# A change to a kernel

A Trainium2 kernel in raw Bass. Each change is traced through the code before it is run; then its result is given, and at the end why.

## The inputs

From the reference program:

~~~python
kernel_name = 'mk_vit_tower_cls_d1_tok_img768_r4_0d3323'
~~~

The reference program's inputs, by name, type and shape:

~~~text
x: float32 [16, 128, 128, 3]
cls_tok: float32 [1, 1, 192]
L0_tok_W: float32 [768, 192]
L0_tok_b: float32 [192]
L0_attn_w_qkv: float32 [192, 768]
L0_attn_temp: float32 [12, 1]
L0_attn_w_out: float32 [768, 192]
L0_attn_b_out: float32 [192]
L0_ffn_ln1_g: float32 [192]
L0_ffn_ln1_b: float32 [192]
L0_ffn_W1: float32 [768, 192]
L0_ffn_b1: float32 [768]
L0_ffn_ln2_g: float32 [768]
L0_ffn_ln2_b: float32 [768]
L0_ffn_W2: float32 [192, 768]
L0_ffn_b2: float32 [192]
L0_ffn_sparsity: float32 []
~~~

## The kernel

This version passes the check below. Parts that the changes do not touch are left out, as marked.

~~~python
from contextlib import ExitStack
import numpy as np
import concourse.bass as bass
from concourse import mybir
from concourse.alu_op_type import AluOpType as ALU
ACT = mybir.ActivationFunctionType
AX = mybir.AxisListType
F32 = mybir.dt.float32
BF16 = mybir.dt.bfloat16
I32 = mybir.dt.int32
F16 = mybir.dt.float16
U16 = mybir.dt.uint16
P = 128
BATCH = 16
PATCHES = 64
SEQ = PATCHES + 1
D = 192
HALF = D // 2
HID = 768
C = HID // P
HEADS = 12
IPT = P // PATCHES
TILES = BATCH // IPT
EPS = 1e-5
N_W = HID * D
WCOLS = N_W // P
HI_ROUNDS = 15
LO_ROUNDS = 16
ROUNDS = HI_ROUNDS + LO_ROUNDS
# ... lines 30 to 38 stand in the diff
LAST_ROUNDS = len(ATTN_PLAN) - 1
PROJECT_0 = 2
# ... lines 41 to 44 left out
def vit_block(nc, x_t, cls_tok, tok_w, rows3, w_qkv, temp_cols, w_out, ln1_gb, w1_flat, w1_t, b1,
              ln2_gb, w2_t, sparsity, head_cols, rows_ident, out):
    ctx = ExitStack()
    with ctx:
        def sb(name, shape, dt=F32):
            return ctx.enter_context(nc.sbuf_tensor(name, shape, dt))
        def pb(name, shape, dt=F32):
            return ctx.enter_context(nc.psum_tensor(name, shape, dt))
        def sem(name):
            return ctx.enter_context(nc.semaphore(name))
# ... lines 55 to 65 left out
        ri_sb = sb("ri_sb", [P, C + 1, P])
        hrows_sb = ri_sb[:, 0:C, :]
# ... lines 68 to 75 stand in the diff
        hn = sb("hn", [P, 2, D])
        hT_all = sb("hT_all", [HALF, 2, TILES * P + 1])
# ... lines 78 to 91 left out
        sp = sb("sp", [P, 2, 2])
# ... lines 93 to 111 left out
        w1t_sb = sb("w1t_sb", [HALF, 2, HID])
        w1neg = sb("w1neg", [HALF, 2, HID], BF16)
# ... lines 114 to 120 stand in the diff
        cg = sb("cg", [P, D])
# ... lines 122 to 127 left out
        gsum = sb("gsum", [P, 2, P + BATCH])
# ... lines 129 to 156 stand in the diff
        ps_l = pb("ps_l", [P, 512])
        ps_o = pb("ps_o", [P, 512])
        ps_t = pb("ps_t", [P, 512])
# ... lines 160 to 171 stand in the diff
        b1_in = sem("b1_in")
        ffn_in = sem("ffn_in")
        memsets = sem("memsets")
        ones_set = sem("ones_set")
# ... lines 176 to 227 left out
        ms_step = sem("ms_step")
        fin_step = sem("fin_step")
        stored = [sem("stored_even"), sem("stored_odd")]
        abs_done = sem("abs_done")
        halves_ready = sem("halves_ready")
        q_step = sem("q_step")
        cand_ready = sem("cand_ready")
        mask_ready = sem("mask_ready")
        part_done = sem("part_done")
# ... lines 237 to 243 stand in the diff
        next_ready = sem("next_ready")
        next_all = sem("next_all")
        tern_step = sem("tern_step")
        scale_ready = sem("scale_ready")
        gb_ready = sem("gb_ready")
        w2g_ready = sem("w2g_ready")
        bet_ready = sem("bet_ready")
# ... lines 251 to 257 stand in the diff
        NJ = len(JOBS)
        starts = [EARLY + TILES + sum(map(len, ATTN_PLAN[:i])) for i in range(len(ATTN_PLAN))]
        rounds_of = {i: {place: starts[i] + k for k, place in enumerate(places)}
                     for i, places in enumerate(ATTN_PLAN)}
        block = ctx.enter_context(nc.Block())
        def job(i):
            t, col, n = JOBS[i]
            return t, CLS_WITH if t == CLS else t, col, n, h1c[:] if t == CLS else h1[:, t, :]
# ... lines 266 to 269 left out
        def hid_half(i):
            return slice(i * HID // 2, (i + 1) * HID // 2)
        def stores_before(i, j):
            return sum(1 if t == CLS else IPT for t, _, _ in JOBS[i:j:2])
# ... lines 274 to 280 stand in the diff
            for t in range(2, TILES):
                sp.dma_start(x_sb[:, t], x_t[t]).then_inc(x_in[t], 16)
                if t == 3:
# ... lines 284 to 289 stand in the diff
            sp.wait_ge(b1_step, 5)
            for j in range(3):
                sp.dma_start(w1q[HALF + j:HALF + j + 1, 1, :], b1_parts[:, j, :]).then_inc(b1_in_w1q, 16)
            for i, (t, _, n) in enumerate(JOBS):
                sp.wait_ge(fin_step, 2 * (i + 1))
                if t == CLS:
                    sp.dma_start(out[:, 0, :], fin[0:n, i % 2, :]).then_inc(stored[i % 2], 16)
                else:
                    for b in range(IPT):
                        sp.dma_start(out[IPT * t + b, 1:SEQ, :],
                                     fin[PATCHES * b:PATCHES * (b + 1), i % 2, :]).then_inc(stored[i % 2], 16)
            for i in range(2):
                sp.wait_ge(stored[i], 16 * stores_before(i, NJ))
        def turn_bank(f):
            return ps_t if f % 2 == 0 else ps_b[:, 0, :]
        def embed_bank(t):
            return (ps_o, ps_b[:, 1, :], ps_l)[t % 3]
        def ffn_turn_bank(j):
            return ps_c if j % 2 == 0 else ps_l
        def hidden_bank(j):
            return ps_w if j % 2 == 0 else ps_b
        def contract_bank(j):
# ... lines 312 to 335 stand in the diff
                    if t == 0:
# ... lines 337 to 341 left out
                for k in ks:
                    last = nc.tensor.matmul(dst, x_sb[:, t, k, :], tokw_sb[:, k, :],
                                            start=(k == 0), stop=(k == C - 1))
                if ks[-1] == C - 1:
                    last.then_inc(tok_done, 1)
            def turn_hn(f):
# ... lines 348 to 351 left out
                for k in range(2):
                    last = nc.tensor.transpose(turn_bank(f)[0:HALF, k * P:k * P + n],
                                               hn[0:n, f % 2, k * HALF:(k + 1) * HALF], ident[0:n, 0:n])
                last.then_inc(hn_turned, 1)
            def project(t, cs):
# ... lines 357 to 364 left out
                for c in cs:
                    for k in range(2):
                        last = nc.tensor.matmul(ps_w[:, c // 3, (c % 3) * n:(c % 3 + 1) * n],
                                                wqkv_sb[:, k, c * P:(c + 1) * P], hT_all[:, k, at:at + n],
                                                start=(k == 0), stop=(k == 1))
                if cs[-1] == C - 1:
                    last.then_inc(w_done, 1)
            def logits(t):
# ... lines 373 to 377 left out
                for b in range(IPT):
                    for c in range(C):
                        j = 2 * (c % 3) + b
                        g = 32 * (c % 4)
                        last = nc.tensor.matmul(ps_l[g:g + 32, b * SEQ:(b + 1) * SEQ],
                                                invm[:, (c // 3) * 6 + j, :], wsq[:, t % 2, c // 3, j, :],
                                                start=(c < 4), stop=(c + 4 >= C), tile_position=(0, g))
                last.then_inc(logits_done, 1)
            def spread(t, cs):
# ... lines 387 to 393 left out
                for c in cs:
                    last = nc.tensor.matmul(ps_b[:, c // 3, (c % 3) * 2 * (SEQ + 1):(c % 3 + 1) * 2 * (SEQ + 1)],
                                            hrows_sb[:, c, :], pi[:, :, :].rearrange("h b n -> h (b n)"),
                                            start=True, stop=True)
                if cs[-1] == C - 1:
                    last.then_inc(spread_done, 1)
            def combine(t, cs):
# ... lines 401 to 406 left out
                for c in cs:
                    last = nc.tensor.matmul(ps_o[:, 0:D], oT[:, t % 2, c, :], wout_sb[:, c, :],
                                            start=(c == 0), stop=(c == C - 1))
                if cs[-1] == C - 1:
                    last.then_inc(out_done, 1)
            def combine_cls():
                pe.wait_ge(ocls_ready, TILES)
                pe.wait_ge(h1_ready, TILES)
                for c in range(C):
                    last = nc.tensor.matmul(ps_o[0:BATCH, 0:D], ocls[:, c, :], wout_sb[:, c, :],
                                            start=(c == 0), stop=(c == C - 1))
                last.then_inc(out_done, 1)
            def beta_row():
                pe.wait_ge(tern_step, 6)
                pe.wait_ge(bet_ready, 1)
                for c in range(C):
                    nc.tensor.matmul(ps_t[:, 0:D], bet_b[:, c, :], w2q[:, c, :], start=(c == 0), stop=(c == C - 1))
            def column_sums():
                pe.wait_ge(w2g_ready, C)
                for c in range(C):
                    last = nc.tensor.matmul(ps_t[:, D:2 * D], ones[:], w2g[:, c, 0:D],
# ... lines 428 to 438 stand in the diff
                    pe.wait_ge(gb_ready, 2)
# ... lines 440 to 446 left out
                for k in range(2):
                    at = 128 + k * width(t)
                    last = nc.tensor.transpose(bank[0:HALF, at:at + P], yn[:, t % 2, k * HALF:(k + 1) * HALF], ident)
                    if t == CLS_WITH:
                        last = nc.tensor.transpose(bank[0:HALF, at + P:at + P + BATCH],
                                                   ync[:, k * HALF:(k + 1) * HALF], ident[0:BATCH, 0:BATCH])
                last.then_inc(yn_turned, 1)
            def hidden(t):
# ... lines 455 to 467 left out
                for c in range(C):
                    if t == 0 and c == C // 2:
                        pe.wait_ge(tern_step, 4)
                    for k in range(2):
                        for j in range(3):
                            rows = HALF + 3 if k == 1 and j == 0 else HALF
                            last = nc.tensor.matmul(hidden_bank(t)[:, c // 3, (c % 3) * n:(c % 3 + 1) * n],
# ... lines 475 to 477 left out
                last.then_inc(hid_done, 1)
            def contract(i):
# ... lines 480 to 490 left out
                                     start=(c == 0), stop=(c == C - 1))
# ... lines 492 to 498 stand in the diff
                embed(1, range(3 * r, 3 * r + 3))
                total(r)
            pe.wait_ge(consts_in, 16)
            for t in range(TILES):
# ... lines 503 to 508 left out
                elif t == TILES - 1:
                    project(1, range(0, 4))
                count(EARLY + t)
                turn_hn(t)
                total(EARLY + t)
# ... lines 514 to 516 left out
            for s in range(TILES):
# ... lines 518 to 526 stand in the diff
                    project(s + 1, range(1, 2))
# ... lines 528 to 537 left out
                if s == LAST_ROUNDS + 1:
                    count(ROUNDS, both=True)
# ... lines 540 to 587 left out
        @block.scalar
# ... lines 589 to 609 stand in the diff
                if f == 0:
                    nc.scalar.copy(hT_all[:, :, P:P + 1], src[:, :, 0:1]).then_inc(hT_ready, 1)
                else:
                    at = (f - 1) * P + (f > 1)
                    nc.scalar.copy(hT_all[:, :, at:at + P], src).then_inc(hT_ready, 1)
            def w_parts(t):
                if t == 0:
                    for b in range(IPT):
                        src = ps_w[:, :, 0:3 * (P + 1)].rearrange("p k (c n) -> p k c n", n=P + 1)
                        yield (src[:, :, :, b * PATCHES:(b + 1) * PATCHES],
                               lambda buf, b=b: buf[:, 0].rearrange("p k (c b) n -> p k c b n", b=IPT)
                               [:, :, :, b, 0:PATCHES])
                else:
                    yield (ps_w[:, :, 0:3 * P].rearrange("p k (j n) -> p k j n", n=PATCHES),
                           lambda buf: buf[:, t % 2, :, :, 0:PATCHES])
            def square_w(t):
# ... lines 626 to 629 left out
                for src, at in w_parts(t):
                    last = nc.scalar.activation(at(wsq), src, ACT.Square)
                last.then_inc(wsq_ready, 1)
            def copy_w(t):
                if t >= 2:
                    act.wait_ge(wp_ready, t - 1)
                for src, at in w_parts(t):
                    last = nc.scalar.copy(at(w_s), src)
                last.then_inc(w_copied, 1)
            def exps(t):
                act.wait_ge(nmx_ready, t + 1)
                for b in range(IPT):
                    nc.scalar.activation(ex[:, b, :], ps_l[:, b * SEQ:(b + 1) * SEQ], ACT.Exp, bias=nmx[:, b:b + 1],
                                         accum_out=sm[:, b:b + 1]).then_inc(exp_done, 1)
            def scale_pi(t):
# ... lines 645 to 647 left out
                for b in range(IPT):
                    nc.scalar.activation(pi[:, b, 0:SEQ], ex[:, b, :], ACT.Copy, scale=rsm[:, b:b + 1],
                                         accum_out=sp[:, 0, b:b + 1]).then_inc(pi_scaled, 1)
            def spread_beta():
                act.wait_ge(gb_ready, 2)
                nc.scalar.copy(bet_b[:], gb2_s[:, 1, :].unsqueeze(2).to_broadcast([P, C, P])).then_inc(bet_ready, 1)
            def take_yT(t):
# ... lines 655 to 660 left out
                for k in range(2):
                    src = ffn_turn_bank(t)[0:HALF, 128 + k * n:128 + (k + 1) * n]
                    nc.scalar.activation(yT[:, t % 2, k, 0:n], src, ACT.Identity,
                                         scale=gb1_s[:, 0, k:k + 1], bias=gb1_s[:, 1, k:k + 1]).then_inc(yT_ready, 1)
                act.wait_ge(yT_ready, 2 * t + 2)
                nc.scalar.copy(y_parts[0:HALF, t % 2, 0, :, 0:n], yT[:, t % 2, :, 0:n]).then_inc(y_first, 1)
# ... lines 667 to 678 left out
            def gamma_w2():
                act.wait_ge(gb_ready, 2)
                act.wait_ge(tern_step, 6)
                for c in range(C):
# ... lines 683 to 707 stand in the diff
                                   [:, :, :, P]).then_inc(wcls_copied, 1)
# ... lines 709 to 749 left out
        def _(pool):
# ... lines 751 to 841 left out
            def add_crow(i):
# ... lines 843 to 848 left out
                nc.gpsimd.tensor_tensor(h, h, crow[0:n, :], ALU.add).then_inc(crow_in_h1, 1)
# ... lines 850 to 874 left out
        @block.vector
# ... lines 876 to 892 stand in the diff
            def q_op(ins):
                steps[0] += 1
                ins.then_inc(q_step, 1)
                dve.wait_ge(q_step, steps[0])
            def col(i):
                return qs[:, i:i + 1]
            q_op(nc.vector.tensor_scalar(col(0), q_sb[:], float(N_W - 1), None, ALU.mult))
            q_op(nc.vector.tensor_scalar(col(1), col(0), ROUND_MAGIC, None, ALU.add))
            q_op(nc.vector.tensor_scalar(col(1), col(1), ROUND_MAGIC, None, ALU.subtract))
# ... lines 902 to 968 stand in the diff
                if f >= 1:
# ... lines 970 to 975 left out
            def take_tok(t):
                dve.wait_ge(tok_done, t + 1)
                src = embed_bank(t)[:, 0:D]
                nc.vector.tensor_tensor(h0[:, t, :], src, tokb_sb, ALU.add).then_inc(h0_ready, 1)
            def norm_front(f):
# ... lines 981 to 986 left out
                nc.vector.tensor_scalar(hn[0:n, i, :], src, mv0[0:n, i, 0:1], rs0[0:n, i, 1:2],
                                        ALU.subtract, ALU.mult).then_inc(hn_ready, 1)
            def temp_cols_in():
                dve.wait_ge(attn_in, 16 * N_ATTN)
                nc.vector.tensor_tensor(tcols[:], hcols_sb[:], temp_rows_sb[:], ALU.mult).then_inc(tcols_ready, 1)
# ... lines 992 to 1003 left out
            def place_norms(t):
# ... lines 1005 to 1009 left out
                nc.vector.tensor_tensor(invm[:, :, :].rearrange("p (c b) h -> p c b h", b=IPT),
                                        tcols[:, :, :].unsqueeze(2).to_broadcast([P, C, IPT, 32]),
                                        inv[:, 1, :].rearrange("p (c b) -> p c b", b=IPT).unsqueeze(3)
                                        .to_broadcast([P, C, IPT, 32]), ALU.mult).then_inc(invm_ready, 1)
# ... lines 1014 to 1020 left out
            def sum_guard(t):
                dve.wait_ge(pi_scaled, 2 * (t + 1))
                nc.vector.tensor_scalar(sp[:, 1, :], sp[:, 0, :], 1e-8, None, ALU.add).then_inc(sp_ready, 1)
            def invert_sum(t):
                dve.wait_ge(sp_ready, t + 1)
                nc.vector.reciprocal(pi[:, :, SEQ], sp[:, 1, :]).then_inc(pi_ready, 1)
# ... lines 1027 to 1051 left out
            def take_out(t):
# ... lines 1053 to 1056 left out
                nc.vector.tensor_tensor(h1[:, t, :] if t < TILES else h1c[:], ps_o[0:n, 0:D], src, ALU.add)\
# ... lines 1058 to 1061 left out
                nc.vector.bn_stats(st1[0:n, t % 2, :], h1[:, t, :] if t < TILES else h1c[:]).then_inc(st1_step, 1)
            def aggr_mid(t):
# ... lines 1064 to 1120 stand in the diff
            def below(m, n=P):
                return sel[0:n, 11, m:m + 1]
# ... lines 1123 to 1129 stand in the diff
            def ternary_1(half):
                dve.wait_ge(tern_step, 2 * half + 1)
                cols = hid_half(half)
                nc.vector.scalar_tensor_tensor(w1q[0:HALF, :, cols], w1t_sb[:, :, cols], above(0, HALF),
                                               w1neg[:, :, cols], ALU.is_gt, ALU.subtract).then_inc(tern_step, 1)
            def ternary_2():
                nc.vector.tensor_scalar(w2neg, w2f_sb[:], below(1), None, ALU.is_lt).then_inc(tern_step, 1)
                dve.wait_ge(tern_step, 5)
                nc.vector.scalar_tensor_tensor(w2q, w2f_sb[:], above(1), w2neg,
                                               ALU.is_gt, ALU.subtract).then_inc(tern_step, 1)
            def scale_gb():
                dve.wait_ge(scale_ready, 1)
                dve.wait_ge(ffn_in, 16 * N_FFN)
                nc.vector.tensor_scalar(gb1_s[:], ln1gb_sb[:], w_scale[0:HALF, 0:1], None, ALU.mult)\
                    .then_inc(gb_ready, 1)
                nc.vector.tensor_scalar(gb2_s[:], ln2gb_sb[:], w_scale[:, 1:2], None, ALU.mult).then_inc(gb_ready, 1)
            def common_rows():
                dve.wait_ge(rows_done, 1)
                nc.vector.tensor_tensor(crow[:], ps_t[:, 0:D], b2_sb, ALU.add).then_inc(rows_ready, 1)
                nc.vector.tensor_scalar(cg[:], ps_t[:, D:2 * D], -1.0, None, ALU.mult).then_inc(rows_ready, 1)
# ... lines 1150 to 1156 left out
            def split_y(t):
# ... lines 1158 to 1162 left out
                nc.vector.tensor_tensor(second, yT[:, t % 2, :, 0:n], first, ALU.subtract).then_inc(y_step, 1)
                dve.wait_ge(y_step, 3 * t - 1)
                nc.vector.tensor_tensor(third, y_rest[:, :, 0:n], second, ALU.subtract).then_inc(y_step, 1)
            def sum_squares(t):
# ... lines 1167 to 1170 left out
                nc.vector.tensor_reduce(gsum[:, t % 2, 0:n], glsq[:, t % 2, :, 0:n].rearrange("p c n -> p n c"),
                                        AX.X, ALU.add).then_inc(gsum_ready, 1)
# ... lines 1173 to 1179 left out
            def add_product(i):
# ... lines 1181 to 1186 left out
                nc.vector.scalar_tensor_tensor(fin[0:n, b, :], contract_bank(i)[0:n, 0:D], ms[0:n, b, 2:3], h,
                                               ALU.mult, ALU.add).then_inc(fin_step, 1)
            def take_mean_off(i):
# ... lines 1190 to 1193 left out
                nc.vector.scalar_tensor_tensor(fin[0:n, b, :], cg[0:n, :], ms[0:n, b, 3:4], fin[0:n, b, :],
                                               ALU.mult, ALU.add).then_inc(fin_step, 1)
            masks(0)
            dve.wait_ge(row_in, 32)
# ... lines 1198 to 1211 stand in the diff
                next_cand(EARLY + t)
# ... lines 1213 to 1215 left out
                next_masks(EARLY + t)
# ... lines 1217 to 1219 left out
                if t == PROJECT_0 + 1:
                    temp_cols_in()
                if t == PROJECT_0 + 3:
                    norms(0)
            for s in range(LAST_ROUNDS + 1):
                rr = rounds_of[s]
                before = rounds_of.get(s - 1, {})
                if s >= 1 and 3 not in before:
                    weigh(s - 1)
                row_max(s)
                if 3 in before:
# ... lines 1231 to 1237 stand in the diff
                    sum_guard(s)
                    invert_sum(s)
                if 0 in rr:
                    next_masks(rr[0])
# ... lines 1242 to 1247 left out
                if s >= 3:
# ... lines 1249 to 1260 stand in the diff
                invert_norms(s + 1)
                if 2 in rr:
                    next_masks(rr[2])
                place_norms(s + 1)
# ... lines 1265 to 1271 stand in the diff
                    lower_statistic()
# ... lines 1273 to 1280 left out
            sum_guard(s)
# ... lines 1282 to 1288 stand in the diff
            guard_norms(s + 1)
# ... lines 1290 to 1305 stand in the diff
            take_chosen()
# ... lines 1307 to 1362 left out
def kernel(x, cls_tok, L0_tok_W, L0_tok_b, L0_attn_w_qkv, L0_attn_temp, L0_attn_w_out, L0_attn_b_out, L0_ffn_ln1_g,
# ... lines 1364 to 1366 left out
    def chunks(a, rows):
# ... lines 1368 to 1374 left out
        at = slice(h % 2 * PATCHES, (h % 2 + 1) * PATCHES)
# ... lines 1376 to 1378 left out
    ins = {
# ... lines 1380 to 1406 left out
~~~

## The check

Each version is built for the chip and then run in the instruction-level simulator with its race detector on. The run must end, and the outputs must be finite and agree with the reference within bounds. A version can fail by a data race, a semaphore race, a deadlock, NaN or inf, wrong values, a read of memory that it has not written, or a refusal by the build. The simulator fills memory that was never written with NaN and refuses most reads of bytes that still belong to an earlier tile.

## Change 1, to the kernel above

~~~diff
--- before.py
+++ after.py
@@ -30,9 +30,11 @@
 BIG = 3.0e38
 LIFT = 2.0 ** 127
 ROUND_MAGIC = 1.5 * 2.0 ** 23
-MCH = WCOLS // P
-ONES_CH = 2
+KEYS = 2 * WCOLS
+MCH = KEYS // P
+ONES_CH = 11
 ONES_COLS = ONES_CH * P
+SIGN_COLS = KEYS - ONES_COLS
 EARLY = 2
 ATTN_PLAN = [(0, 1, 2, 3), (0, 2, 3), (0, 1, 2, 3), (0, 1, 2, 3), (0, 1, 2, 3), (0, 1)]
 assert EARLY + TILES + sum(map(len, ATTN_PLAN)) == ROUNDS and len(ATTN_PLAN) == TILES - 2
@@ -68,8 +70,10 @@
         ident = ri_sb[:, C, :]
         ones = sb("ones", [P, P])
         ones_bf = sb("ones_bf", [P, P], BF16)
-        twos_bf = sb("twos_bf", [P, 2], BF16)
-        half_n = sb("half_n", [P, 2], BF16)
+        twos_bf = sb("twos_bf", [P, 2, 2], BF16)
+        to_first = sb("to_first", [P, P], BF16)
+        to_second = sb("to_second", [P, P], BF16)
+        to_own = sb("to_own", [P, P], BF16)
         neg_half = sb("neg_half", [P, 1])
         h0 = sb("h0", [P, TILES, D])
         h0c = sb("h0c", [BATCH, D])
@@ -114,7 +118,7 @@
         gb1_s = sb("gb1_s", [HALF, 2, 2])
         gb2_s = sb("gb2_s", [P, 2, C])
         w2_work = sb("w2_work", [P, 2, WCOLS])
-        hi_value = w2_work[:, :, :]
+        hi_value = w2_work[:, :, :].rearrange("p i n -> p (i n)")
         w2q, w2neg = (w2_work[:, i, :].rearrange("p (c n) -> p c n", n=D) for i in range(2))
         w2g = sb("w2g", [P, C, D + 1])
         bet_b = sb("bet_b", [P, C, P])
@@ -129,28 +133,24 @@
         mom = sb("mom", [P, 2, 2])
         ms = sb("ms", [P, 2, 4])
         fin = sb("fin", [P, 2, D])
-        w1f_sb = sb("w1f_sb", [P, WCOLS])
         w2f_sb = sb("w2f_sb", [P, C, D])
-        w2f = w2f_sb[:, :, :].rearrange("p c n -> p (c n)")
-        flat = [w1f_sb[:, :], w2f]
-        absw = sb("absw", [P, 2, WCOLS])
-        hi16 = sb("hi16", [P, 2, WCOLS], U16)
-        lo16 = sb("lo16", [P, 2, WCOLS], U16)
-        wide = sb("wide", [P, 2, WCOLS])
-        cmask = sb("cmask", [P, 2, WCOLS], BF16)
-        asum = sb("asum", [P, 2])
-        part = sb("part", [P, 4], F16)
-        signs = sb("signs", [P, WCOLS - ONES_COLS], BF16)
-        cand_off = sb("cand_off", [P, 2])
-        cand = sb("cand", [P, 2])
-        base = sb("base", [P, 2, 2])
-        rise = sb("rise", [P, 2])
+        flat = sb("flat", [P, KEYS])
+        absw = sb("absw", [P, KEYS])
+        hi16 = sb("hi16", [P, KEYS], U16)
+        lo16 = sb("lo16", [P, KEYS], U16)
+        wide = sb("wide", [P, KEYS])
+        cmask = sb("cmask", [P, KEYS], BF16)
+        asum = sb("asum", [P, 1])
+        part = sb("part", [P, 3], F16)
+        signs = sb("signs", [P, SIGN_COLS], BF16)
+        cand = sb("cand", [P, 1])
+        base = sb("base", [P, 1])
         q_sb = sb("q_sb", [P, 1])
         qs = sb("qs", [P, 12])
-        hi_f = sb("hi_f", [P, 2])
-        hi_top = sb("hi_top", [P, 2])
-        bits = sb("bits", [P, 4, 2], I32)
+        hi_top = sb("hi_top", [P, 1])
+        bits = sb("bits", [P, 3], I32)
         sel = sb("sel", [P, 12, 2])
+        s_own = bits[:, 2:3].bitcast(F32)
         w_scale = sb("w_scale", [P, 2])
         ps_w = pb("ps_w", [P, 2, 512])
         ps_b = pb("ps_b", [P, 2, 512])
@@ -160,12 +160,13 @@
         ps_c = pb("ps_c", [P, 512])
         cnt_part = ps_c[:, 0:2]
         cnt_all = ps_c[:, 4:6]
+        cnt_own = ps_c[:, 4:5]
         asum_all = ps_c[:, 8:10]
         x_in = [sem(f"x_in{t}") for t in range(TILES)]
         tokw_in = sem("tokw_in")
         consts_in = sem("consts_in")
         row_in = sem("row_in")
-        flat_in = [sem("w1_flat_in"), sem("w2_flat_in")]
+        flat_in = sem("flat_in")
         q_in = sem("q_in")
         wqkv_in = sem("wqkv_in")
         attn_in = sem("attn_in")
@@ -237,7 +238,6 @@
         part_copied = sem("part_copied")
         count_done = sem("count_done")
         base_ready = sem("base_ready")
-        rise_ready = sem("rise_ready")
         hi_value_ready = sem("hi_value_ready")
         low_step = sem("low_step")
         select_step = sem("select_step")
@@ -251,7 +251,7 @@
         rows_done = sem("rows_done")
         rows_ready = sem("rows_ready")
         N_ATTN = 3
-        N_FFN = 3
+        N_FFN = 4
         CLS = TILES
         JOBS = [(t, 0, P) for t in range(TILES)]
         JOBS.insert(CLS_WITH + 1, (CLS, P, BATCH))
@@ -274,7 +274,7 @@
         @block.sync
         def _(sp):
             sp.dma_start(x_sb[:, 0], x_t[0]).then_inc(x_in[0], 16)
-            sp.dma_start(flat[0], w1_flat).then_inc(flat_in[0], 16)
+            sp.dma_start(flat[0:PATCHES, :], w1_flat.rearrange("(p r) n -> p (r n)", r=2)).then_inc(flat_in, 16)
             sp.dma_start(x_sb[:, 1], x_t[1]).then_inc(x_in[1], 16)
             sp.dma_start(h0c[:], cls_tok.partition_broadcast(BATCH)).then_inc(row_in, 16)
             sp.dma_start(rows3_sb[:], rows3.partition_broadcast(P)).then_inc(row_in, 16)
@@ -284,6 +284,7 @@
                     sp.dma_start(wqkv_sb[:], w_qkv).then_inc(wqkv_in, 16)
             sp.dma_start(wout_sb[:], w_out).then_inc(attn_in, 16)
             sp.dma_start(w1t_sb[:], w1_t).then_inc(ffn_in, 16)
+            sp.dma_start(w2f_sb[:], w2_t).then_inc(ffn_in, 16)
             sp.dma_start(b1_rest, b1).then_inc(b1_in, 16)
             sp.dma_start(ln1gb_sb[:], ln1_gb).then_inc(ffn_in, 16)
             sp.dma_start(ln2gb_sb[:], ln2_gb).then_inc(ffn_in, 16)
@@ -312,24 +313,25 @@
             return ps_t if j % 2 == 0 else ps_o
         def cands(r):
             return r + 1 if r < HI_ROUNDS else r + 2
+        def key_scale(r):
+            return 2.0 ** (r - HI_ROUNDS if r < HI_ROUNDS else r - ROUNDS)
         @block.tensor
         def _(pe):
             def count(r, both=False):
                 pe.wait_ge(mask_ready, r + 1)
-                for m in range(2):
-                    chunks = MCH if both or m == 0 else ONES_CH
-                    for k in range(chunks):
-                        last = nc.tensor.matmul(cnt_part[:, m:m + 1], cmask[:, m, k * P:(k + 1) * P],
-                                                twos_bf[:, both:both + 1], start=(k == 0), stop=(k == chunks - 1))
+                chunks = MCH if both else ONES_CH
+                for k in range(chunks):
+                    last = nc.tensor.matmul(cnt_part, cmask[:, k * P:(k + 1) * P], twos_bf[:, int(both), :],
+                                            start=(k == 0), stop=(k == chunks - 1))
                 last.then_inc(part_done, 1)
             def total(r, both=False):
                 pe.wait_ge(part_copied, r + 1)
                 if not both:
-                    nc.tensor.matmul(cnt_all, ones_bf[:], half_n[:], start=True, stop=False)
-                    nc.tensor.matmul(cnt_all, ones_bf[:], part[:, 0:2], start=False, stop=False)
-                    last = nc.tensor.matmul(cnt_all, ones_bf[:], part[:, 2:4], start=False, stop=True)
+                    nc.tensor.matmul(cnt_own, to_own[:], part[:, 2:3], start=True, stop=False)
+                    nc.tensor.matmul(cnt_own, to_first[:], part[:, 0:1], start=False, stop=False)
+                    last = nc.tensor.matmul(cnt_own, to_second[:], part[:, 1:2], start=False, stop=True)
                 else:
-                    last = nc.tensor.matmul(cnt_all, ones_bf[:], part[:, 0:4:3], start=True, stop=True)
+                    last = nc.tensor.matmul(cnt_all, ones_bf[:], part[:, 0:2], start=True, stop=True)
                 last.then_inc(count_done, 1)
             def embed(t, ks):
                 if ks[0] == 0:
@@ -428,11 +430,9 @@
                                             start=(c == 0), stop=(c == C - 1))
                 last.then_inc(rows_done, 1)
             def spread_next():
-                pe.wait_ge(next_ready, 2)
-                for m in range(2):
-                    last = nc.tensor.transpose(ps_t[:, m * P:(m + 1) * P],
-                                               sel[:, 0, m:m + 1].to_broadcast([P, P]), ident)
-                last.then_inc(next_all, 1)
+                pe.wait_ge(next_ready, 1)
+                nc.tensor.transpose(ps_t[:, P:2 * P], s_own.to_broadcast([P, P]), ident)
+                nc.tensor.transpose(ps_t[:, 0:P], sel[:, 0, 0:1].to_broadcast([P, P]), ident).then_inc(next_all, 1)
             def turn_yn(t):
                 pe.wait_ge(yn_ready, t + 1)
                 if t == 0:
@@ -492,7 +492,7 @@
                 pe.wait_ge(gsum_ready, ht + 1)
                 nc.tensor.matmul(dst[0:n, D + 1:D + 2], gsum[:, ht % 2, at:at + n], ones[:, 0:1],
                                  start=True, stop=True).then_inc(ffn_done, 1)
-            pe.wait_ge(ones_set, 4)
+            pe.wait_ge(ones_set, 3)
             embed(0, range(C))
             for r in range(EARLY):
                 count(r)
@@ -518,9 +518,11 @@
                 rr = rounds_of.get(s, {})
                 ahead = s + 1 < TILES
                 if s == 1:
-                    pe.wait_ge(abs_done, 2)
+                    pe.wait_ge(abs_done, 1)
                     pe.wait_ge(mask_ready, rr[0] + 1)
-                    nc.tensor.matmul(asum_all, ones[:], asum[:], start=True, stop=True)
+                    for m in range(2):
+                        own = slice(m * PATCHES, (m + 1) * PATCHES)
+                        nc.tensor.matmul(asum_all[:, m:m + 1], ones[own, :], asum[own, :], start=True, stop=True)
                 if 0 in rr:
                     count(rr[0])
                 if 2 <= s < TILES - 1:
@@ -589,21 +591,21 @@
         def _(act):
             act.dma_start(tokw_sb[:], tok_w).then_inc(tokw_in, 16)
             act.dma_start(q_sb[:], sparsity.partition_broadcast(P)).then_inc(q_in, 16)
-            act.dma_start(w2f_sb[:], w2_t).then_inc(flat_in[1], 16)
+            act.dma_start(flat[PATCHES:P, :], w2_t.rearrange("(p r) c n -> p (r c n)", r=2)).then_inc(flat_in, 16)
             act.dma_start(ri_sb[:], rows_ident).then_inc(consts_in, 16)
             act.dma_start(temp_rows_sb[:], temp_cols.partition_broadcast(P)).then_inc(attn_in, 16)
             act.dma_start(hcols_sb[:], head_cols).then_inc(attn_in, 16)
             def signs_of(r):
                 act.wait_ge(cand_ready, cands(r))
                 if r == 0:
-                    act.wait_ge(halves_ready, 2)
+                    act.wait_ge(halves_ready, 1)
                 keys = hi16 if r < HI_ROUNDS else lo16
-                with nc.allow_low_precision(reason="whole numbers up to WCOLS are exact in float16"):
-                    nc.scalar.activation(signs[:], keys[:, 1, ONES_COLS:], ACT.Sign, bias=cand[:, 1:2], scale=-1.0,
-                                         accum_out=part[:, 1:2])
+                with nc.allow_low_precision(reason="whole numbers up to SIGN_COLS are exact in float16"):
+                    nc.scalar.activation(signs[:], keys[:, ONES_COLS:], ACT.Sign, bias=cand[:], scale=-key_scale(r),
+                                         accum_out=part[:, 2:3])
             def copy_part(r):
                 act.wait_ge(part_done, r + 1)
-                nc.scalar.copy(part[:, 0:4:3], cnt_part).then_inc(part_copied, 1)
+                nc.scalar.copy(part[:, 0:2], cnt_part).then_inc(part_copied, 1)
             def copy_hT(f):
                 act.wait_ge(hn_turned, f + 1)
                 src = turn_bank(f)[0:HALF, 0:2 * P].rearrange("p (k n) -> p k n", k=2)
@@ -683,25 +685,24 @@
                     nc.scalar.activation(w2g[:, c, 0:D], w2q[:, c, :], ACT.Copy, scale=gb2_s[:, 0, c:c + 1])\
                         .then_inc(w2g_ready, 1)
             def lift_hi(m):
-                act.wait_ge(halves_ready, m + 1)
-                nc.scalar.activation(hi_value[:, m, :], hi16[:, m, :], ACT.Copy, scale=65536.0)\
+                act.wait_ge(halves_ready, 1)
+                cols = slice(m * WCOLS, (m + 1) * WCOLS)
+                nc.scalar.activation(hi_value[:, cols], hi16[:, cols], ACT.Copy, scale=65536.0)\
                     .then_inc(hi_value_ready, 1)
-            def magnitudes(m):
-                nc.scalar.activation(absw[:, m, :], flat[m], ACT.Abs, accum_out=asum[:, m:m + 1]).then_inc(abs_done, 1)
+            def magnitudes():
+                nc.scalar.activation(absw[:], flat[:], ACT.Abs, accum_out=asum[:]).then_inc(abs_done, 1)
             for r in range(EARLY):
                 lift_hi(r)
                 signs_of(r)
                 copy_part(r)
-            act.wait_ge(flat_in[0], 16)
-            magnitudes(0)
             for t in range(TILES):
                 r = EARLY + t
                 signs_of(r)
                 copy_part(r)
                 copy_hT(t)
-                if t == 0:
-                    act.wait_ge(flat_in[1], 16)
-                    magnitudes(1)
+                if t == 1:
+                    act.wait_ge(flat_in, 32)
+                    magnitudes()
                 if t == PROJECT_0 + 2:
                     act.wait_ge(w_done, 1)
                     nc.scalar.copy(wcls[:], ps_w[:, :, 0:3 * (P + 1)].rearrange("p k (c n) -> p k c n", n=P + 1)
@@ -876,17 +877,20 @@
         def _(dve):
             nc.vector.memset(ones[:], 1.0).then_inc(ones_set, 1)
             nc.vector.memset(ones_bf[:], 1.0).then_inc(ones_set, 1)
-            nc.vector.memset(twos_bf[:, 0:1], 2.0)
-            nc.vector.memset(twos_bf[:, 1:2], 2.0 / LIFT).then_inc(ones_set, 1)
-            nc.vector.memset(half_n[:, 0:1], 0.0)
-            nc.vector.memset(half_n[:, 1:2], float(WCOLS - ONES_COLS)).then_inc(ones_set, 1)
-            nc.vector.memset(part[:, 2:3], 0.0)
+            for m in range(2):
+                own, other = (slice(n * PATCHES, (n + 1) * PATCHES) for n in (m, 1 - m))
+                for i, v in enumerate((2.0, 2.0 / LIFT)):
+                    nc.vector.memset(twos_bf[own, i, m:m + 1], v)
+                    nc.vector.memset(twos_bf[own, i, 1 - m:2 - m], 0.0)
+                nc.vector.memset(to_own[own, own], 1.0)
+                nc.vector.memset(to_own[own, other], 0.0)
+            nc.vector.memset(to_first[:, 0:PATCHES], 1.0)
+            nc.vector.memset(to_first[:, PATCHES:P], 0.0)
+            nc.vector.memset(to_second[:, 0:PATCHES], 0.0)
+            nc.vector.memset(to_second[:, PATCHES:P], 1.0).then_inc(ones_set, 1)
             nc.vector.memset(y_parts[HALF:HALF + 3, :, 0, 1, :], 1.0).then_inc(memsets, 1)
-            nc.vector.memset(cand_off[:, 0:1], 0.5)
-            nc.vector.memset(cand_off[:, 1:2], 0.0)
             def first_cands(rounds):
-                nc.vector.memset(cand[:, 0:1], 2.0 ** (rounds - 1))
-                nc.vector.memset(cand[:, 1:2], 2.0 ** (rounds - 1) - 0.5).then_inc(cand_ready, 1)
+                nc.vector.memset(cand[:], 0.5 - 0.5 ** (rounds + 1)).then_inc(cand_ready, 1)
             first_cands(HI_ROUNDS)
             dve.wait_ge(q_in, 16)
             steps = [0]
@@ -902,67 +906,48 @@
             q_op(nc.vector.tensor_tensor(col(2), col(1), col(0), ALU.is_gt))
             q_op(nc.vector.tensor_tensor(col(2), col(1), col(2), ALU.subtract))
             q_op(nc.vector.tensor_scalar(col(4), col(2), 0.0, float(N_W - 1), ALU.max, ALU.min))
-            q_op(nc.vector.tensor_scalar(col(8), col(4), 2.0, None, ALU.mult))
+            q_op(nc.vector.tensor_scalar(col(8), col(4), 2.0, float(SIGN_COLS * PATCHES), ALU.mult, ALU.subtract))
             q_op(nc.vector.tensor_tensor(col(3), col(0), col(2), ALU.subtract))
             q_op(nc.vector.tensor_scalar(col(6), col(3), -1.0, 1.0, ALU.mult, ALU.add))
             q_op(nc.vector.tensor_scalar(col(7), col(3), 0.0, None, ALU.is_gt))
             q_op(nc.vector.tensor_tensor(col(7), col(2), col(7), ALU.add))
             q_op(nc.vector.tensor_scalar(col(5), col(7), 0.0, float(N_W - 1), ALU.max, ALU.min))
-            for m in range(2):
-                dve.wait_ge(flat_in[m], 16)
-                v = flat[m].bitcast(U16).rearrange("p (n e) -> p n e", e=2)
-                nc.vector.tensor_scalar(hi16[:, m, :], v[:, :, 1], 0x7FFF, None, ALU.bitwise_and)\
-                    .then_inc(halves_ready, 1)
-            def step(r):
-                return 2.0 ** ((HI_ROUNDS if r < HI_ROUNDS else ROUNDS) - 1 - r)
+            words = flat[:, :].bitcast(U16).rearrange("p (n e) -> p n e", e=2)
+            dve.wait_ge(flat_in, 32)
+            nc.vector.tensor_scalar(hi16[:], words[:, :, 1], 0x7FFF, None, ALU.bitwise_and).then_inc(halves_ready, 1)
             def masks(r):
                 dve.wait_ge(cand_ready, cands(r))
                 keys = hi16 if r < HI_ROUNDS else lo16
                 if r == 0:
-                    dve.wait_ge(halves_ready, 2)
-                nc.vector.tensor_scalar(cmask[:, 0, :], keys[:, 0, :], cand[:, 0:1], None, ALU.is_lt)
-                nc.vector.tensor_scalar(cmask[:, 1, 0:ONES_COLS], keys[:, 1, 0:ONES_COLS], cand[:, 1:2], None,
-                                        ALU.is_lt).then_inc(mask_ready, 1)
-                set_base(r)
-            def set_base(r):
-                nc.vector.tensor_scalar(base[:, r % 2, :], cand[:], step(r) / 2, None, ALU.subtract)\
-                    .then_inc(base_ready, 1)
-            def test(r):
+                    dve.wait_ge(halves_ready, 1)
+                nc.vector.tensor_scalar(cmask[:, 0:ONES_COLS], keys[:, 0:ONES_COLS], key_scale(r), cand[:],
+                                        ALU.mult, ALU.is_lt).then_inc(mask_ready, 1)
+                nc.vector.tensor_scalar(base[:], cand[:], 2.0, 0.5, ALU.mult, ALU.subtract).then_inc(base_ready, 1)
+            def next_cand(r):
                 dve.wait_ge(count_done, r + 1)
-                nc.vector.tensor_scalar(rise[:], cnt_all, col(8), step(r), ALU.is_le, ALU.mult)\
-                    .then_inc(rise_ready, 1)
-            def next_cand(r):
-                dve.wait_ge(rise_ready, r + 1)
                 dve.wait_ge(base_ready, r + 1)
-                nc.vector.tensor_tensor(cand[:], base[:, r % 2, :], rise[:], ALU.add).then_inc(cand_ready, 1)
+                nc.vector.scalar_tensor_tensor(cand[:], cnt_own, col(8), base[:], ALU.is_le, ALU.add)\
+                    .then_inc(cand_ready, 1)
             def next_masks(r):
                 if r == HI_ROUNDS - 1:
                     dve.wait_ge(cand_ready, cands(r) + 1)
                     low_keys()
+                if r + 1 < ROUNDS:
                     masks(r + 1)
-                elif r + 1 < ROUNDS:
-                    keys = hi16 if r + 1 < HI_ROUNDS else lo16
-                    nc.vector.tensor_scalar(cmask[:, 0, :], keys[:, 0, :], rise[:, 0:1], base[:, r % 2, 0:1],
-                                            ALU.subtract, ALU.is_lt)
-                    nc.vector.tensor_scalar(cmask[:, 1, 0:ONES_COLS], keys[:, 1, 0:ONES_COLS], rise[:, 1:2],
-                                            base[:, r % 2, 1:2], ALU.subtract, ALU.is_lt).then_inc(mask_ready, 1)
-                    dve.wait_ge(cand_ready, cands(r + 1))
-                    set_base(r + 1)
             def low_keys():
-                nc.vector.tensor_tensor(hi_f[:], cand[:], cand_off[:], ALU.subtract).then_inc(low_step, 1)
+                nc.vector.tensor_scalar(hi_top[:], cand[:], 65536.0, None, ALU.mult).then_inc(low_step, 1)
                 dve.wait_ge(low_step, 1)
-                nc.vector.tensor_scalar(hi_top[:], hi_f[:], 65536.0, None, ALU.mult).then_inc(low_step, 1)
-                dve.wait_ge(low_step, 2)
                 dve.wait_ge(hi_value_ready, 2)
                 for m in range(2):
-                    v = flat[m].bitcast(U16).rearrange("p (n e) -> p n e", e=2)
-                    nc.vector.scalar_tensor_tensor(wide[:, m, :], hi_value[:, m, :], hi_top[:, m:m + 1], v[:, :, 0],
+                    cols = slice(m * WCOLS, (m + 1) * WCOLS)
+                    nc.vector.scalar_tensor_tensor(wide[:, cols], hi_value[:, cols], hi_top[:], words[:, cols, 0],
                                                    ALU.subtract, ALU.add).then_inc(low_step, 1)
                 for m in range(2):
-                    dve.wait_ge(low_step, 3 + m)
-                    nc.vector.tensor_scalar(lo16[:, m, :], wide[:, m, :], 0.0, 65535.0, ALU.max, ALU.min)\
+                    cols = slice(m * WCOLS, (m + 1) * WCOLS)
+                    dve.wait_ge(low_step, 2 + m)
+                    nc.vector.tensor_scalar(lo16[:, cols], wide[:, cols], 0.0, 65535.0, ALU.max, ALU.min)\
                         .then_inc(low_step, 1)
-                dve.wait_ge(low_step, 6)
+                dve.wait_ge(low_step, 5)
                 first_cands(LO_ROUNDS)
             def stats_front(f):
                 n = BATCH if f == 0 else P
@@ -1064,57 +1049,52 @@
                 n = P if t < TILES else BATCH
                 dve.wait_ge(st1_step, 2 * t + 1)
                 nc.vector.bn_aggr(mv1[0:n, t, :], st1[0:n, t % 2, :]).then_inc(st1_step, 1)
-            done = [0]
-            s_lo = bits[:, 3, :].bitcast(F32)
-            def sel_op(ins):
-                done[0] += 1
-                ins.then_inc(select_step, 1)
-                dve.wait_ge(select_step, done[0])
             def lower_statistic():
+                nc.vector.tensor_copy(bits[:, 0:1], hi_top[:]).then_inc(select_step, 1)
                 dve.wait_ge(cand_ready, ROUNDS + 2)
-                sel_op(nc.vector.tensor_tensor(bits[:, 0, :], cand[:], cand_off[:], ALU.subtract))
-                sel_op(nc.vector.tensor_copy(bits[:, 1, :], hi_f[:]))
-                sel_op(nc.vector.tensor_scalar(bits[:, 2, :], bits[:, 1, :], 16, None, ALU.logical_shift_left))
-                sel_op(nc.vector.tensor_tensor(bits[:, 3, :], bits[:, 2, :], bits[:, 0, :], ALU.bitwise_or))
+                nc.vector.tensor_copy(bits[:, 1:2], cand[:]).then_inc(select_step, 1)
+                dve.wait_ge(select_step, 2)
+                nc.vector.tensor_tensor(bits[:, 2:3], bits[:, 0:1], bits[:, 1:2], ALU.bitwise_or)\
+                    .then_inc(select_step, 1)
             def low_masks():
-                dve.wait_ge(abs_done, 2)
+                dve.wait_ge(abs_done, 1)
                 dve.wait_ge(part_done, ROUNDS)
-                for m in range(2):
-                    last = nc.vector.tensor_scalar(cmask[:, m, :], absw[:, m, :], s_lo[:, m:m + 1], LIFT,
-                                                   ALU.is_le, ALU.mult)
-                last.then_inc(mask_ready, 1)
-            def smallest_above(m):
+                dve.wait_ge(select_step, 3)
+                nc.vector.tensor_scalar(cmask[:], absw[:], s_own, LIFT, ALU.is_le, ALU.mult).then_inc(mask_ready, 1)
+            def smallest_above():
                 dve.wait_ge(mask_ready, ROUNDS + 1)
-                nc.vector.tensor_tensor_reduce(out=wide[:, m, :], in0=cmask[:, m, :], in1=absw[:, m, :],
+                nc.vector.tensor_tensor_reduce(out=wide[:], in0=cmask[:], in1=absw[:],
                                                scale=1.0, scalar=BIG, op0=ALU.add, op1=ALU.min,
-                                               accum_out=sel[:, 0, m:m + 1]).then_inc(next_ready, 1)
+                                               accum_out=sel[:, 0, 0:1]).then_inc(next_ready, 1)
+            s_lo = ps_t[:, P:2 * P:PATCHES]
             def compare_counts():
                 dve.wait_ge(count_done, ROUNDS + 1)
                 nc.vector.tensor_scalar(sel[:, 3, :], cnt_all, 0.5, col(5), ALU.mult, ALU.is_gt)\
                     .then_inc(select_step, 1)
             def choose_low():
-                dve.wait_ge(select_step, 5)
+                dve.wait_ge(next_all, 1)
+                dve.wait_ge(select_step, 4)
                 nc.vector.tensor_tensor(sel[:, 4, :], sel[:, 3, :], s_lo, ALU.mult).then_inc(select_step, 1)
                 nc.vector.tensor_scalar(sel[:, 5, :], sel[:, 3, :], -1.0, 1.0, ALU.mult, ALU.add).then_inc(select_step, 1)
                 nc.vector.tensor_scalar(sel[:, 8, :], s_lo, col(6), None, ALU.mult).then_inc(select_step, 1)
             def least_next():
                 dve.wait_ge(next_all, 1)
-                nc.vector.tensor_reduce(sel[:, 2, :], ps_t[:, 0:2 * P].rearrange("p (m k) -> p m k", m=2),
+                nc.vector.tensor_reduce(sel[:, 2, :], ps_t[:, 0:P].rearrange("p (m k) -> p m k", m=2),
                                         AX.X, ALU.min).then_inc(select_step, 1)
             def choose_next():
-                dve.wait_ge(select_step, 9)
+                dve.wait_ge(select_step, 8)
                 nc.vector.tensor_tensor(sel[:, 6, :], sel[:, 5, :], sel[:, 2, :], ALU.mult).then_inc(select_step, 1)
             def take_chosen():
-                dve.wait_ge(select_step, 10)
+                dve.wait_ge(select_step, 9)
                 nc.vector.tensor_tensor(sel[:, 7, :], sel[:, 4, :], sel[:, 6, :], ALU.add).then_inc(select_step, 1)
             def weigh_chosen():
-                dve.wait_ge(select_step, 11)
+                dve.wait_ge(select_step, 10)
                 nc.vector.tensor_scalar(sel[:, 9, :], sel[:, 7, :], col(3), None, ALU.mult).then_inc(select_step, 1)
             def threshold():
-                dve.wait_ge(select_step, 12)
+                dve.wait_ge(select_step, 11)
                 nc.vector.tensor_tensor(sel[:, 10, :], sel[:, 8, :], sel[:, 9, :], ALU.add).then_inc(select_step, 1)
             def negative_threshold():
-                dve.wait_ge(select_step, 13)
+                dve.wait_ge(select_step, 12)
                 nc.vector.tensor_scalar(sel[:, 11, :], sel[:, 10, :], -1.0, None, ALU.mult).then_inc(select_step, 1)
             def above(m, n=P):
                 return sel[0:n, 10, m:m + 1]
@@ -1123,7 +1103,7 @@
             def negatives_1(half):
                 if half == 0:
                     dve.wait_ge(ffn_in, 16 * N_FFN)
-                    dve.wait_ge(select_step, 14)
+                    dve.wait_ge(select_step, 13)
                 cols = hid_half(half)
                 nc.vector.tensor_scalar(w1neg[:, :, cols], w1t_sb[:, :, cols], below(0, HALF), None, ALU.is_lt)\
                     .then_inc(tern_step, 1)
@@ -1198,14 +1178,12 @@
             stats_front(0)
             aggr_front(0)
             for r in range(EARLY):
-                test(r)
                 next_cand(r)
                 next_masks(r)
                 if r == 0:
                     norm_front(0)
             for t in range(TILES):
                 take_tok(t)
-                test(EARLY + t)
                 stats_front(t + 1)
                 if t == PROJECT_0 + 4:
                     guard_norms(0)
@@ -1231,7 +1209,6 @@
                     weigh(s - 1)
                 soft_scale(s)
                 if 0 in rr:
-                    test(rr[0])
                     next_cand(rr[0])
                 if s == 1:
                     nc.vector.tensor_scalar(w_scale[:], asum_all, 1.0 / N_W, None, ALU.mult).then_inc(scale_ready, 1)
@@ -1249,12 +1226,9 @@
                     stats_mid(s - 3)
                     aggr_mid(s - 3)
                 if 1 in rr:
-                    test(rr[1])
                     next_cand(rr[1])
                     next_masks(rr[1])
                 norms(s + 1)
-                if 2 in rr:
-                    test(rr[2])
                 guard_norms(s + 1)
                 if 2 in rr:
                     next_cand(rr[2])
@@ -1265,7 +1239,6 @@
                 if s >= 1:
                     sum_dots(s - 1)
                 if 3 in rr:
-                    test(rr[3])
                     next_cand(rr[3])
                     next_masks(rr[3])
                 if s == LAST_ROUNDS:
@@ -1282,7 +1255,7 @@
             stats_mid(s - 3)
             invert_sum(s)
             aggr_mid(s - 3)
-            smallest_above(0)
+            smallest_above()
             sum_dots(s - 1)
             norms(s + 1)
             invert_att(s - 1)
@@ -1290,16 +1263,15 @@
             scale_gb()
             invert_norms(s + 1)
             place_norms(s + 1)
-            smallest_above(1)
             take_out(s - 2)
             stats_mid(s - 2)
             compare_counts()
             row_max(s + 1)
             aggr_mid(s - 2)
-            choose_low()
             weigh(s)
             norm_mid(0)
             soft_scale(s + 1)
+            choose_low()
             least_next()
             choose_next()
             take_out(s - 1)
~~~

### Trace

1. Hunks in order.
- Constants: KEYS = 2304, MCH = 18, ONES_CH = 11, ONES_COLS = 1408, SIGN_COLS = 896 (WCOLS = 768*192/128 = 1152).
- Tiles: `twos_bf` gains a column per matrix; `to_first`, `to_second` and `to_own` are new; `half_n` goes.
- `hi_value` is flattened. `flat` becomes one tile with w1 in partitions 0-63 and w2 in 64-127. absw, hi16, lo16, wide, cmask, asum, part, cand, base and bits are reshaped; `rise` and `hi_f` go.
- PSUM: `cnt_own` = ps_c column 4. Semaphores: one `flat_in`, no `rise_ready`, N_FFN = 4.
- DMAs: two half loads of flat, plus w2f_sb on sp.
- PE: count, total, spread_next, ones_set 3, and two asum matmuls over 64 partitions.
- ACT: signs_of, copy_part, lift_hi, one magnitudes.
- DVE: memsets, masks and next_cand in scaled form, low_keys, lower_statistic, renumbered select_step, one smallest_above, a moved choose_low.

2. Does the scaled search give the same bits? `first_cands(15)` sets 0.5 - 2^-16. Round 0 tests key*2^-15 < 0.5 - 2^-16, that is key < 2^14 - 0.5. Then base = 2*cand - 0.5 and cand = base + bit, so round 1 tests key*2^-14 < 0.5 - 2^-15 + bit, that is key < 2^13 - 0.5 + bit*2^14. In general cand_r = integer + 0.5 - 2^(r-16). After round 14, cand = integer + 0.5 - 0.5, the exact high part. The low search starts at 0.5 - 2^-17 and after 16 rounds ends on an integer too. At most about 17 significant bits are needed, so fp32 is exact. Removing `cand_off` is therefore sound.

3. Are the counts right per matrix? In count, `cmask[:, k*P:(k+1)*P]` is stationary, so cnt_part[c, m] sums over partitions weighted by `twos_bf[:, 0, m]`, which is 2 only on matrix m's half. The largest entry is 11*64*2 = 1408, exact in fp16. With both, it is 18*64*2 = 2304, even, also exact in fp16. LIFT * 2/LIFT = 2, and 2^-126 is still a normal bf16.
In total, `to_own` sums signs within a half, `to_first` sends column 0 to outputs 0-63, and `to_second` sends column 1 to outputs 64-127. The result is 2*ones + (2*lt - 896*64). The comparison uses `col(8)` = 2k - SIGN_COLS*64. These agree.
The Sign input is cand - key*scale, never zero because of the half offset. The sign sum is at most 896, exact.

4. Is any part of `part` unwritten now that its memset is gone? Columns 0:2 come from copy_part and column 2 from signs_of, both before part_copied in ACT's queue. The final total reads only 0:2. All three to_ matrices are filled on both halves, twos_bf at all eight half-by-entry places. The third ones_set increment is on the last memset; with ones and ones_bf that makes 3, matching `pe.wait_ge(ones_set, 3)`. VectorE is strict FIFO by the Trainium skill's TensorE page, and the earlier memsets stand ahead of the incrementing one.

5. Loop semaphores. cand_ready: 1 at start, 16 after round 14, 17 after the low first_cands, 33 after round 30. cands(14)+1 = 16, cands(15) = 17, ROUNDS+2 = 33: met.
base_ready rises once per masks(r); next_cand(r) waits r+1. Does next_cand overwrite cand under a reader? `dve.wait_ge(count_done, r + 1)` implies the mask and ACT's signs are finished (through part_copied), and base_ready covers the base read. masks(r+1) rewrites base only after cand_ready. cmask is rewritten only after its count is done. The single base buffer is enough.

6. low_keys: hi_top takes low_step to 1, wide to 2 and 3, lo16 waits 2+m and goes to 4 and 5, and the wait for 5 precedes first_cands. hi_value needs two lift_hi calls, made in the two EARLY trips. first_cands overwrites cand after hi_top has read it. `hi_top` and `words` are ordered by earlier waits.

7. flat_in: both DMAs share one semaphore on two queues. A partial count could mislead, but every printed wait is 32, the full sum, as the Trainium skill's DMA page requires. The rearrange merges two whole rows per partition, which fits contiguous host arrays; the host lines are left out.
ffn_in now receives w1t, w2f, ln1gb and ln2gb: 4*16, as N_FFN says. ternary_2 reads w2f_sb after negatives_1's ffn_in wait on the same engine.

8. asum: ACT writes [P, 1], abs_done 1, and PE waits for 1. The two matmuls contract 64 rows at partitions 0 and 64, each into its own column of ps_c. Could the row tiles overlap? The Trainium skill's PSUM page says different row tiles may not access one bank at the same time, with silently wrong sums at 1-2 columns. These are two back-to-back one-column fp32 matmuls on row groups 0-63 and 64-127, all four quadrants, with nothing between them. This remains an open risk on silicon; the TensorE page also says matmuls start and complete in program order. In queue order the values are correct: column 8 the w1 sum, column 9 the w2 sum, and the second start clears bits but no data. Against DVE and ACT the bank is idle: mask_ready for rr[0] follows the previous next_cand. The read for w_scale follows count_done of rr[0], and the next count needs a later mask.

9. Selection. lower_statistic increments select_step to 1, 2, 3; hi_top is a multiple of 65536 below 2^31 and cand is an integer up to 65535, so the OR is right. low_masks waits for 3. smallest_above follows mask_ready ROUNDS+1 and raises next_ready to 1. spread_next puts s_own along ps_t columns 128-255 and the minima along 0-127. s_lo picks columns 128 and 192, partitions 0 and 64: w1 and w2. least_next splits columns 0-127 into 64s.
Counts: compare 4, choose_low 5-7, least_next 8, choose_next 9, take_chosen 10, weigh_chosen 11, threshold 12, negative 13. Each wait (4, 8, 9, 10, 11, 12, 13) matches.

10. Is ps_t overwritten while s_lo is read? beta_row writes it only after `pe.wait_ge(tern_step, 6)`, which follows negative_threshold. Each DVE instruction takes only one PSUM tensor operand. choose_low moved next to least_next, which already waited for next_all there, so no new cycle arises. The call of spread_next is left out, but its wait is now satisfied earlier on DVE.

11. Removed test calls only drop earlier DVE waits; next_cand takes over the count_done wait. Space grows by about 5.4 KB per partition (flat adds 4608, the to_ matrices 768); the total cannot be formed from the printed lines.

12. Weighing: arithmetic, counts and buffers agree. The riskiest new access is the s_lo read of ps_t, closed by `dve.wait_ge(next_all, 1)`. The remaining doubts are the two row-tile asum matmuls in one bank and the unseen space total. The forecast is a pass.

Verdict before the run: it passes the check (chance of passing: 77 in 100).

### Result

The version failed with a data race.

~~~text
PsumBankConflict: PSUM bank conflict (core 0): PE WRITE(ps_c) and the earlier PE WRITE(ps_c) both use PSUM bank 7, partitions 0-31, and nothing orders them: the earlier instruction is PE instruction #319 and engine PE is only synchronized with PE instructions through #304. PSUM collision: two Tensor Engine matmuls from different row tiles (stationary operands at SBUF partitions 0 and 64, tiling mode 64x128) write the same PSUM bank quadrant (partitions 0-127 and 0-127) without ordering. The PE array runs different row tiles of one tiling mode concurrently; on trn2 this is NRT error 1004 (PSUM_COLLISION) at 4 or more fp32 columns per matmul and silently wrong sums at 1-2 columns.
Prior Instruction I-497 :  PE Matmult wait:S[mask_ready]>=15 out=[dt.float32@ps_c_set+8:[[512, 128], [1, 1]]] in=[dt.float32@asum_set:[[1, 64], [1, 1]], dt.float32@ones_set:[[128, 64], [1, 128]]] start_tensor_calc=True stop_tensor_calc=True tile_size=(64, 128) tile_position=(0, 0) 
Current Instruction I-498 :  PE Matmult out=[dt.float32@ps_c_set+9:[[512, 128], [1, 1]]] in=[dt.float32@asum_set+64:[[1, 64], [1, 1]], dt.float32@ones_set+8192:[[128, 64], [1, 128]]] start_tensor_calc=True stop_tensor_calc=True tile_size=(64, 128) tile_position=(64, 0) 
Prior Instruction Traceback:
  File
~~~

## Trying a fix

Step 8 already named this risk: PE writes I-497 and I-498, at tile positions (0, 0) and (64, 0), put ps_c columns 8 and 9 into bank 7. Its fallback on queue order fails: PE is synchronized only through #304, and I-497 is #319.

~~~diff
--- before.py
+++ after.py
@@ -231,4 +231,5 @@
         stored = [sem("stored_even"), sem("stored_odd")]
         abs_done = sem("abs_done")
+        asum_step = sem("asum_step")
         halves_ready = sem("halves_ready")
         q_step = sem("q_step")
@@ -523,5 +524,7 @@
                     for m in range(2):
                         own = slice(m * PATCHES, (m + 1) * PATCHES)
-                        nc.tensor.matmul(asum_all[:, m:m + 1], ones[own, :], asum[own, :], start=True, stop=True)
+                        nc.tensor.matmul(asum_all[:, m:m + 1], ones[own, :], asum[own, :], start=True, stop=True)\
+                            .then_inc(asum_step, 1)
+                        pe.wait_ge(asum_step, m + 1)
                 if 0 in rr:
                     count(rr[0])
~~~

Each sum now raises asum_step on completion, and PE waits for 1 before the second matmul and for 2 before the next count. Both sums run only at s == 1, so the counts match, and no other engine is needed for either wait. One semaphore is added where the change dropped two. The main risk is a later fault that this race hid, in the final selection or the space total; a pass is likelier. Chance of passing: 82 in 100.

The patched version passed the check.

The run confirms that a wait on each sum's completion closes the conflict, and that no second fault fails the check; the patched version was not run on a chip. The patch cures the fault and keeps the split sums. It gives up any overlap of the two matmuls. The wait for 2, before the next full-height `count`, was not tested alone, so its need is not shown.

## Why change 1 failed

The deciding rule, in the message and on the Trainium skill's PSUM page, is that software must order two TensorE writes from different row tiles of one tiling mode into one bank and quadrant; disjoint columns do not help. With one column each, the sums, and `w_scale` with them, could come out silently wrong on a chip (this kernel on a chip: not run). Before the change, one full-height matmul over a two-column `asum` protected these lines.

The trace in hindsight. Step 8 reached the cause. It quoted the rule and the silent error, then wrote "This remains an open risk on silicon" and set queue order against it. That order was assumed to cover row tiles without being checked: the PSUM page leaves the order between row tiles to software. The printed loop was enough to settle it, since no wait stands between its two trips.

Step 12 then listed the pair as a remaining doubt, named the harmless `s_lo` read as the riskiest access, and forecast a pass.

The recounted numbers of steps 2, 3, 5 and 9 hold. The other doubt, the space total of step 11, did not arise: the failing version reached simulation, and the patched version passed.

To carry over. When a change splits a full-height matmul into matmuls over parts of the partitions, check whether different row tiles of one tiling mode write one PSUM bank and quadrant with no wait on the earlier write's completion between them. TensorE queue order does not close that, and separate columns do not either.
